# A change to a kernel

A Trainium2 kernel in raw Bass. Each change is traced through the code before it is run; then its result is given, and at the end why.

## The inputs

The reference program's inputs, by name, type and shape:

~~~text
x: float32 [8, 64, 1024]
ctx_2048: float32 [8, 1601, 1024]
mask_BxSx4224_bf0: bool [8, 64, 2112]
L0_xattn_wq: float32 [1024, 1024]
L0_xattn_wk: float32 [1024, 1024]
L0_xattn_wv: float32 [1024, 1024]
L0_xattn_wo: float32 [1024, 1024]
L0_attn_w_qkv: float32 [3072, 1024]
L0_attn_w_out: float32 [1024, 1024]
L0_ffn_Wg: float32 [8, 1024, 1024]
L0_ffn_Wu: float32 [8, 1024, 1024]
L0_ffn_Wd: float32 [8, 1024, 1024]
L0_ffn_Wr: float32 [1024, 8]
L0_ffn_temperature: float32 [1]
~~~

## The kernel

This version passes the check below. Parts that the changes do not touch are left out, as marked.

~~~python
import concourse.bass as bass
from concourse import mybir
from contextlib import ExitStack
F32 = mybir.dt.float32
F32R = mybir.dt.float32r
BF16 = mybir.dt.bfloat16
I32 = mybir.dt.int32
ALU = mybir.AluOpType
ACT = mybir.ActivationFunctionType
AX = mybir.AxisListType
P = 128
B, QL, D, KV = 8, 64, 1024, 1601
C = D // P
TOK = B * QL
TT = TOK // P
H, DH = 16, 64
NE, F = 8, 1024
HALF = 512
UNIT = 2048
RING = 4
# ... lines 21 to 36 left out
O_QK = 0
O_V = O_QK + 16
O_WO = O_V + 8
# ... lines 40 to 49 stand in the diff
SCALE = 1.0 / 32.0
HEAD_SCALE = 0.125
CENTER = 0.36787944117144233
LOWER = 0.21231792754821915
UPPER = 0.5
def released():
    silent, table = 0, []
    def unit(sem, value):
        nonlocal silent
        if sem is None:
            silent += 1
            sem, value = "unit_used", silent
        table.append((sem, value))
# ... lines 63 to 91 left out
class Steps:
    def __init__(self, engine, sem):
        self.engine, self.sem, self.n, self.k, self.i, self.per = engine, sem, 0, 0, 0, 0
    def done(self, ins):
        ins.then_inc(self.sem, 1)
        self.k += 1
# ... lines 98 to 104 left out
def perceiver_block(nc, x_d, ctx_d, keys_d, tail_d, w_d, wr_d, temp_d, ident_d, rope_d, route_d, count_d, out_d):
    with ExitStack() as ctx:
        def sb(name, shape, dt=F32):
            return ctx.enter_context(nc.sbuf_tensor(name, shape, dt))
# ... lines 109 to 113 left out
        x_norm_d = nc.dram_tensor("x_norm", (TOK, D), F32).ap()
        ps = ctx.enter_context(nc.psum_tensor("ps", [P, 8, HALF], F32))
# ... lines 116 to 118 left out
        xq = sb("xq", [P, (B + 1) * C * QL])
        act_hi = sb("act_hi", [P, C, TOK], F32R)
        act_lo = sb("act_lo", [P, C, TOK], F32R)
        ident = sb("ident", [P, P])
        ident = ident[:, :]
        wr_hi = sb("wr_hi", [P, C, NE], F32R)
        wr_lo = sb("wr_lo", [P, C, NE], F32R)
        eps = sb("eps", [P, 1])
        stats = sb("stats", [P, TT, 2, 6])
        mv = sb("mv", [P, TT, 2])
        std = sb("std", [P, TT])
        rstd = sb("rstd", [P, TT])
# ... lines 131 to 137 stand in the diff
        x_reloaded = sem("x_reloaded")
        x_mid_stored = sem("x_mid_stored")
        x_mid_loaded = [sem(f"x_mid_loaded{t}") for t in range(TT)]
# ... lines 141 to 150 left out
        dve_step = sem("dve_step")
# ... lines 152 to 154 left out
        xn_ready = sem("xn_ready")
# ... lines 156 to 199 left out
        count_loaded = sem("count_loaded")
# ... lines 201 to 208 left out
        list_ready = sem("list_ready")
        target_ready = sem("target_ready")
        gathered = [sem(f"gathered{n}") for n in range(NT)]
# ... lines 212 to 217 left out
        y_done = sem("y_done")
        scattered = sem("scattered")
        pool_passed = sem("pool_passed")
        meta_ready = sem("meta_ready")
        with ExitStack() as phase:
            def pb(name, shape, dt=F32):
                return phase.enter_context(nc.sbuf_tensor(name, shape, dt))
# ... lines 225 to 230 left out
            cols = pb("cols", [QL, 4, 2])
# ... lines 232 to 247 left out
        with ExitStack() as phase:
            with ExitStack() as early:
                def eb(name, shape, dt=F32):
                    return early.enter_context(nc.sbuf_tensor(name, shape, dt))
                rows = eb("rows", [P, NT, D])
                y = eb("y", [P, NT, D])
                sel = eb("sel", [P, TT, CAP], BF16)
                token_w = eb("token_w", [P, TT, ITEMS, LIST], BF16)
                item_list = eb("item_list", [P, TT, LIST], BF16)
                listed = eb("listed", [P, NT, LIST])
                slot_token = eb("slot_token", [P, NT])
                slot_w = eb("slot_w", [P, NT])
                source = eb("source", [P, NT], I32)
                target = eb("target", [P, 2, NT], I32)
                target_w = eb("target_w", [P, NT])
                count_b = eb("count_b", [P, 3, P], BF16)
                member_b = eb("member_b", [P, TT * NE], BF16)
# ... lines 265 to 270 stand in the diff
            route_c = pb("route_c", [P, ROUTE])
            places = route_c[:, 0:CAP]
            expert_ids = route_c[:, CAP:CAP + NE]
            earlier_expert = route_c[:, CAP + NE:CAP + NE + NE * NE]
# ... lines 275 to 280 stand in the diff
                return qkt[:, :, :].rearrange("p (s c) n -> p s (c n)", s=2)[:, t - 2, :]
            return (xn1 if n == 0 else xn2)[:, t % 2, :]
        v = x
# ... lines 284 to 286 left out
        assert len(free) == U_FFN + NE * PER_EXPERT
        block = ctx.enter_context(nc.Block())
        @block.sync
        def _(sp):
            def load(k, src, per=0, i=0, dst=None):
                if k >= RING:
                    sp.wait_ge(lo_done, k - RING + 1 + per * i)
                sp.dma_start(raw[:, k % RING, :] if dst is None else dst, src).then_inc(landed[k % RING], 16)
            def load_keys(k, b, per=0, i=0, first=False):
# ... lines 296 to 299 left out
                if first:
                    for s in range(2):
                        sp.wait_ge(kv_stored[s], 16 * 8)
                sp.dma_start(view[:, :, KTAIL:], new_k_d[:, :, bass.ds(b * QL, QL)]).then_inc(new_landed, 16)
            def load_values(k, b, per=0, i=0):
# ... lines 305 to 308 left out
                sp.dma_start(raw[0:QL, (k + 6) % RING, D:2 * D],
                             new_v_d[bass.ds(b * QL, QL), :]).then_inc(new_landed, 16)
            for t in range(TT):
                sp.dma_start(x[:, t, :], x_d[t * P:(t + 1) * P, :]).then_inc(x_loaded[t], 16)
                if t == 0:
                    sp.dma_start(ident, ident_d).then_inc(ident_loaded, 16)
            for k in range(RING):
                load(k, w_d[k])
            sp.dma_start(wr_raw[:, :, :], wr_d).then_inc(router_loaded, 16)
            sp.dma_start(temp, temp_d).then_inc(temp_loaded, 16)
# ... lines 319 to 325 left out
            with sp.Fori(0, 3) as i:
# ... lines 327 to 329 left out
                    load_values(k + 7, 2 * i + (s + 1), 2 * PER_BATCH, i)
            load_values(k0 + 7 * PER_BATCH, B - 1)
            with sp.Fori(0, (U_FFN + NE * PER_EXPERT - U_WO) // RING) as i:
# ... lines 333 to 339 stand in the diff
                    for k in range(PER_EXPERT):
                        load(U_FFN + NE * PER_EXPERT + k, w_d[PER_EXPERT * e + (W_FFN + k)], PER_EXPERT, j)
        @block.gpsimd
        def _(pool):
# ... lines 344 to 357 left out
            pool.dma_start(x_mid_d, xq[:, 0:TT * D]).then_inc(x_mid_stored, 16)
            pool.wait_ge(x_mid_stored, 16)
            for t in range(TT):
                pool.wait_ge(ho_ready, t + 1)
                pool.dma_start(x[:, t, :], x_mid_d[:, t * D:(t + 1) * D]).then_inc(x_mid_loaded[t], 16)
# ... lines 363 to 365 left out
            for t in range(TT):
                pool.wait_ge(xn_ready, 2 * TT + t + 1)
                pool.dma_start(x_norm_d[t * P:(t + 1) * P, :], xn_rows(2, t)).then_inc(x_norm_stored, 16)
            pool.dma_start(out_d.rearrange("(t p) d -> p t d", p=P), x[:, :, :]).then_inc(scattered, 16)
            def gather(e):
                pool.wait_ge(list_ready, e + 1)
# ... lines 372 to 379 stand in the diff
                    for n in range(NT):
                        pool.wait_ge(y_done, 4 * e + (2 * g + n + 2))
# ... lines 382 to 389 stand in the diff
                if e + 1 < NE:
                    gather(e + 1)
# ... lines 392 to 398 stand in the diff
                    scatter(j + NE)
                    pool.wait_ge(scattered, 64 * j + (64 * (NE + 1) + 16))
        TURN_BANK = 2
        LIST_BANK = 5
        FIRST_BANK = 7
        Y_BANK = (6, 2)
# ... lines 405 to 418 left out
        def _(act):
            def split(k, per=0, i=0, kind=None, used=None):
# ... lines 421 to 426 left out
                elif k >= RING:
                    name, value = free[k - RING + per]
                    grows = free[k - RING + 2 * per][1] - value
                    act.wait_ge(release[name], grows * i + (value - grows) if per else value)
                act.activation(part(hi, k, kind), part(raw, k, kind), ACT.Copy).then_inc(hi_done, 1)
# ... lines 432 to 434 left out
            def transposed_hi(n, t):
                for h in range(2):
                    j = 2 * t + h
                    act.wait_ge(ln_turned, 2 * TT * n + j + 1)
                    act.activation(act_hi[:, 4 * h:4 * h + 4, t * P:(t + 1) * P],
                                   ps[:, LN_BANK + j % 4, :].rearrange("p (c n) -> p c n", c=4),
                                   ACT.Copy).then_inc(ln_hi, 1)
# ... lines 442 to 455 left out
            act.activation(wr_hi[:, :, :], wr_raw[:, :, :], ACT.Copy).then_inc(wr_hi_done, 1)
            for k in range(U_Q, U_KEYS0):
                split(k + AHEAD)
            def q_hi(s, b, i=0):
                if s >= 2:
                    act.wait_ge(s_ready, 4 * (s - 1) + 8 * i)
                act.activation(qs[:, s % 2, :, 0:QL], q[:, b, :, :], ACT.Copy).then_inc(q_hi_done, 1)
            def score_rows(s, j, i=0):
# ... lines 464 to 468 left out
                act.activation(lorow[:, j % 2, 0:w], ps[QL:P, j, 0:w], ACT.Copy).then_inc(lorow_ready, 1)
# ... lines 470 to 473 left out
            def ot_hi(s, b, i=0):
                act.wait_ge(ot_ready, s + 1 + 2 * i)
                act.activation(act_hi[:, :, bass.ds(b * QL, QL)], ps[:, 6, :].rearrange("p (c n) -> p c n", c=C),
                               ACT.Copy).then_inc(ot_hi_done, 1)
            def step(s, i=0, loop=False, nxt=True):
                per = 2 * PER_BATCH if loop else 0
                k0 = U_KEYS0 + 7 + PER_BATCH * s
                for pos in range(0 if nxt else 7, PER_BATCH):
# ... lines 482 to 492 left out
                    if pos == (4 if nxt else 7):
                        if not nxt:
                            ot_hi(s - 1, s - 1)
                        for h, (a, e) in enumerate(((0, 8), (8, NCH))):
                            act.wait_ge(pt_ready, 2 * s + h + 1 + 4 * i)
                            act.activation(pt[:, a:e, 0:QL],
                                           ps[:, 4 + h, 0:(e - a) * QL].rearrange("p (k n) -> p k n", n=QL),
                                           ACT.Copy).then_inc(pt_hi_done, 1)
# ... lines 501 to 504 left out
                    if pos == 13:
                        act.wait_ge(o_ready, s + 1 + 2 * i)
                        act.activation(olo[:, :], ps[QL:P, 6:8, :].rearrange("p a n -> p (a n)"),
                                       ACT.Copy).then_inc(olo_ready, 1)
# ... lines 509 to 530 left out
            def v_copy(n):
# ... lines 532 to 535 left out
                act.activation(v[:, t, g * HALF:(g + 1) * HALF], ps[:, n % 2, :], ACT.Copy).then_inc(v_copied, 1)
            def heads_t(t):
                for w in range(2):
                    act.wait_ge(tq_ready, 2 * t + w + 1)
                    act.activation(qkt[:, C * w:C * (w + 1), :].rearrange("p c n -> p (c n)"),
                                   ps[:, TQ_BANK + 2 * w:TQ_BANK + 2 * w + 2, :].rearrange("p a n -> p (a n)"),
                                   ACT.Copy).then_inc(tq_evac, 1)
# ... lines 543 to 545 left out
            def heads_p(t):
                act.wait_ge(hpt_ready, t + 1)
                for a in range(2):
                    for b in range(2):
                        heads_a = pth[b * QL:(b + 1) * QL, :, :].rearrange("p (m a) n -> p m a n", a=2)[:, :, a, :]
                        act.activation(heads_a, ps[a * QL:(a + 1) * QL, P_BANK[t]:P_BANK[t] + 2, :]
                                       .rearrange("p k (j n) -> p (k j) n", n=P)
                                       [:, :, b * QL:(b + 1) * QL], ACT.Copy).then_inc(hpt_evac, 1)
            def heads_hi(t):
                act.wait_ge(ho_ready, t + 1)
                act.activation(act_hi[:, :, t * P:(t + 1) * P].rearrange("p c (b n) -> p b c n", b=2),
                               ps[:, HO_BANK:HO_BANK + 2, :].rearrange("p b (c n) -> p b c n", c=C),
                               ACT.Copy).then_inc(ho_hi, 1)
# ... lines 559 to 591 left out
            act.activation(small[:, 14, 29:30], eps[:, :], ACT.Exp).then_inc(y_done, 1)
            act.wait_ge(z_ready, 1)
            act.activation(small[:, 1, :], small[:, 0, :], ACT.Exp, scale=-1.0).then_inc(ez_ready, 1)
            act.wait_ge(dist_ready, 1)
            act.activation(small[:, 5, :], small[:, 4, :], ACT.Exp, scale=-1.0 / 0.1).then_inc(edist_ready, 1)
            act.activation(small[:, 6, :], small[:, 4, :], ACT.Exp, scale=-1.0 / 0.3).then_inc(edist_ready, 1)
            def turned_hi(e):
# ... lines 599 to 605 stand in the diff
                    for k in range(AHEAD):
                        split(u0 + k, PER_EXPERT, e)
                    turned_hi(e)
                for k in range(PER_EXPERT):
                    if more or k + AHEAD < PER_EXPERT:
                        split(u0 + k + AHEAD, PER_EXPERT, e, used=(gu_ready, 8 * e + 1) if k == 0 else None)
                    if k < 8:
                        act.wait_ge(gu_ready, 8 * e + (k + 1))
                        act.activation(silu[:, k % 2, :], ps[:, k % 2, 0:CAP], ACT.Silu).then_inc(silu_done, 1)
                    if k == 7 and more:
                        turned_hi(e + 1)
                    if k in (9, 11):
                        g = (k - 9) // 2
# ... lines 619 to 632 stand in the diff
        @block.vector
        def _(dve):
            steps = Steps(dve, dve_step)
            def split(k, per=0, i=0, kind=None):
                dve.wait_ge(hi_done, k + 1 + per * i)
                dve.tensor_tensor(part(lo, k, kind), part(raw, k, kind), part(hi, k, kind),
                                  ALU.subtract).then_inc(lo_done, 1)
            def moments(t):
                for h in range(2):
                    steps.done(dve.bn_stats(stats[:, t, h, :], x[:, t, h * HALF:(h + 1) * HALF]))
                steps.wait()
                dve.bn_aggr(mv[:, t, :], stats[:, t, :, :].rearrange("p h n -> p (h n)")).then_inc(stats_ready, 1)
            def normalise(n, t):
# ... lines 646 to 650 left out
                dve.tensor_scalar(xn_rows(n, t), x[:, t, :], mv[:, t, 0:1], rstd[:, t:t + 1],
                                  ALU.subtract, ALU.mult).then_inc(xn_ready, 1)
            def transposed_lo(n, t):
                for h in range(2):
                    j = 2 * t + h
                    to = (slice(None), slice(4 * h, 4 * h + 4), slice(t * P, (t + 1) * P))
                    dve.wait_ge(ln_hi, 2 * TT * n + j + 1)
                    dve.tensor_tensor(act_lo[to], ps[:, LN_BANK + j % 4, :].rearrange("p (c n) -> p c n", c=4),
                                      act_hi[to], ALU.subtract).then_inc(ln_lo, 1)
# ... lines 660 to 672 left out
            dve.tensor_tensor(wr_lo[:, :, :], wr_raw[:, :, :], wr_hi[:, :, :], ALU.subtract).then_inc(wr_split, 1)
# ... lines 674 to 696 left out
            def q_lo(s, b, i=0):
                dve.wait_ge(q_hi_done, s + 1 + 2 * i)
                dve.tensor_tensor(qs[:, s % 2, :, QL:P], q[:, b, :, :], qs[:, s % 2, :, 0:QL],
                                  ALU.subtract).then_inc(q_split, 1)
            def score_add(s, j, i=0):
# ... lines 702 to 707 left out
                dve.tensor_tensor(S[0:QL, s % 2, at:at + w], ps[0:QL, j, 0:w], lorow[:, j % 2, 0:w],
                                  ALU.add).then_inc(s_evac, 1)
            def row_max(s, i=0):
# ... lines 711 to 713 left out
                dve.tensor_scalar(nb[:, s % 2:s % 2 + 1], mx[:, s % 2:s % 2 + 1], -SCALE, None,
                                  ALU.mult).then_inc(negmax_ready, 1)
            def ot_lo(s, b, i=0):
                dve.wait_ge(ot_hi_done, s + 1 + 2 * i)
                dve.tensor_tensor(act_lo[:, :, bass.ds(b * QL, QL)], ps[:, 6, :].rearrange("p (c n) -> p c n", c=C),
                                  act_hi[:, :, bass.ds(b * QL, QL)], ALU.subtract).then_inc(ot_split, 1)
            def step(s, i=0, loop=False, nxt=True):
                per = 2 * PER_BATCH if loop else 0
                k0 = U_KEYS0 + 7 + PER_BATCH * s
                for pos in range(0 if nxt else 7, PER_BATCH):
# ... lines 724 to 734 left out
                    if pos == (4 if nxt else 7):
                        if not nxt:
                            ot_lo(s - 1, s - 1)
                        for h, (a, e) in enumerate(((0, 8), (8, NCH))):
                            dve.wait_ge(pt_hi_done, 2 * s + h + 1 + 4 * i)
                            dve.tensor_tensor(pt[:, a:e, QL:P],
                                              ps[:, 4 + h, 0:(e - a) * QL].rearrange("p (k n) -> p k n", n=QL),
                                              pt[:, a:e, 0:QL], ALU.subtract).then_inc(pt_split, 1)
# ... lines 743 to 746 left out
                    if pos == 13:
                        dve.wait_ge(olo_ready, s + 1 + 2 * i)
                        dve.tensor_tensor(O[:, :], ps[0:QL, 6:8, :].rearrange("p a n -> p (a n)"), olo[:, :],
                                          ALU.add).then_inc(o_evac, 1)
# ... lines 751 to 753 left out
                        dve.tensor_scalar(O[:, :], O[:, :], rinv[:, s % 2:s % 2 + 1], None,
                                          ALU.mult).then_inc(o_norm, 1)
# ... lines 756 to 775 left out
            def add(base, out, bank, g, t):
                dve.wait_ge(out_ready, out + g * TT + t + 1)
                to = x[:, t, g * HALF:(g + 1) * HALF]
                dve.tensor_tensor(to, ps[:, bank, :], to, ALU.add).then_inc(evacuated, 1)
# ... lines 780 to 798 left out
            def rope(g, t, i):
                n = 4 * g + t
                bank = 4 * g + t
# ... lines 802 to 812 left out
                dve.tensor_tensor(qk[:, t, bass.ds(i * D + g * HALF, HALF)], a, b, ALU.add).then_inc(evacuated, 1)
# ... lines 814 to 821 left out
            def heads_scores(t):
                dve.wait_ge(hs_ready, t + 1)
                s3 = sc[:, t % 2, :].rearrange("p (h n) -> p h n", n=DH)
                dve.scalar_tensor_tensor(out=s3, in0=ps[:, S_BANK:S_BANK + 2, :].rearrange("p a (c n) -> p (a c) n", n=DH),
                                         scalar=HEAD_SCALE, in1=mask_t.unsqueeze(1).to_broadcast([P, H, DH]),
                                         op0=ALU.mult, op1=ALU.add).then_inc(hs_used, 1)
# ... lines 828 to 830 left out
                dve.tensor_tensor(s3, s3, hmx.unsqueeze(2).to_broadcast([P, H, DH]),
                                  ALU.subtract).then_inc(hs_shifted, 1)
            def heads_norm(t):
# ... lines 834 to 839 left out
                dve.tensor_tensor(s3, s3, hinv.unsqueeze(2).to_broadcast([P, H, DH]),
                                  ALU.mult).then_inc(hp_ready, 1)
            def heads_out(t):
                dve.wait_ge(ho_hi, t + 1)
                to = [a[:, :, t * P:(t + 1) * P].rearrange("p c (b n) -> p b c n", b=2) for a in (act_lo, act_hi)]
                dve.tensor_tensor(to[0], ps[:, HO_BANK:HO_BANK + 2, :].rearrange("p b (c n) -> p b c n", c=C), to[1],
                                  ALU.subtract).then_inc(ho_split, 1)
# ... lines 847 to 876 left out
            def sm3(j):
                return small[:, j, :].rearrange("p (t e) -> p t e", e=NE)
            def dep(ins):
                steps.done(ins)
                steps.wait()
# ... lines 882 to 887 left out
            for j, column in enumerate((token_p, token_t)):
                steps.done(dve.tensor_copy(token_w[:, :, :, j], column.unsqueeze(2).to_broadcast([P, TT, ITEMS])))
            dep(dve.reciprocal(temp, temp))
            dve.wait_ge(logits_ready, 1)
            dve.tensor_scalar(sm(0), ps[:, LOGITS_BANK, 0:TT * NE], temp, None, ALU.mult).then_inc(z_ready, 1)
            dve.wait_ge(ez_ready, 1)
            dep(dve.tensor_scalar(sm(2), sm(1), 1.0, None, ALU.add))
            dep(dve.reciprocal(sm(3), sm(2)))
            steps.done(dve.tensor_scalar(sm(8), sm(3), -1.0, CENTER, ALU.mult, ALU.add))
            dep(dve.tensor_scalar(sm(7), sm(3), LOWER, None, ALU.is_ge))
# ... lines 898 to 904 stand in the diff
            steps.done(dve.tensor_tensor(larger, other, own, ALU.is_lt))
            steps.wait()
            steps.done(dve.scalar_tensor_tensor(out=sm(7), in0=sm(3), scalar=UPPER, in1=sm(7),
                                                op0=ALU.is_le, op1=ALU.mult))
            dep(dve.tensor_tensor(equal, equal, earlier_expert.rearrange("p (e j) -> p e j", j=NE).unsqueeze(1)
                                  .to_broadcast([P, TT, NE, NE]), ALU.mult))
            steps.done(dve.tensor_reduce(small[:, 10, 0:TT], sm3(7), AX.X, ALU.max))
            dep(dve.tensor_tensor(larger, larger, equal, ALU.max))
            steps.done(dve.tensor_scalar(small[:, 10, TT:2 * TT], small[:, 10, 0:TT], 0.5, None, ALU.is_lt))
            dep(dve.tensor_reduce(sm3(11), larger, AX.X, ALU.add))
            none = small[:, 10, TT:2 * TT].unsqueeze(2).to_broadcast([P, TT, NE])
            dep(dve.scalar_tensor_tensor(out=sm3(13), in0=sm3(11), scalar=2.0, in1=none, op0=ALU.is_lt, op1=ALU.mult))
            dep(dve.tensor_tensor(sm(0), sm(7), sm(13), ALU.max))
# ... lines 918 to 920 left out
            dep(dve.tensor_tensor(sm3(1), later3, token_id.unsqueeze(2).to_broadcast([P, TT, NE]), ALU.add))
            dep(dve.tensor_tensor(sm3(2), rank3, sm3(1), ALU.subtract))
            dep(dve.tensor_tensor(sm3(2), sm3(2), sm3(0), ALU.mult))
# ... lines 924 to 935 stand in the diff
            dep(dve.tensor_tensor(sm(5), sm(5), sm(6), ALU.add))
            dep(dve.tensor_reduce(small[:, 14, 0:TT], sm3(5), AX.X, ALU.add))
            dep(dve.tensor_scalar(small[:, 14, 0:TT], small[:, 14, 0:TT], 1e-8, None, ALU.max))
# ... lines 939 to 986 stand in the diff
                for t in range(TT):
                    dve.tensor_scalar(sel[:, t, :], places, item_slot[:, t, of], None,
                                      ALU.is_equal).then_inc(sel_built, 1)
                dve.tensor_copy(item_list[:, :, :], token_w[:, :, of, :].rearrange("p t a k -> p t (a k)"))\
# ... lines 991 to 1012 stand in the diff
                    for k in range(AHEAD):
                        split(u0 + k, PER_EXPERT, e)
                    build_list(e, bass.ds(e, 1))
# ... lines 1016 to 1018 left out
                for k in range(PER_EXPERT):
                    if more or k + AHEAD < PER_EXPERT:
                        split(u0 + k + AHEAD, PER_EXPERT, e)
                    if k < 8:
# ... lines 1023 to 1028 left out
                        dve.tensor_tensor(h_lo[:, k, :], silu[:, k % 2, :], h_hi[:, k, :],
                                          ALU.subtract).then_inc(h_split, 1)
                    if k == 1 and more:
                        build_list(e + 1, bass.ds(e + 1, 1))
                    if k == 3 and more:
                        take_list(e + 1)
                    if k == 7 and more:
                        turned_lo(e + 1)
                    if k == 8 and not more and not first:
                        overflow()
            turned_lo(0)
            with dve.Fori(0, NE - 1) as e:
                steps.loop(e, 22)
# ... lines 1042 to 1048 stand in the diff
                    item(j + NE, U_FFN, True, False)
                    steps.end(0)
        @block.tensor
        def _(pe):
            def unit_ready(k, per=0, i=0):
                pe.wait_ge(lo_done, k + 1 + per * i)
            def three(out, a_hi, a_lo, b_hi, b_lo, first, last):
                pe.matmul(out, a_hi, b_hi, start=first, stop=False)
                pe.matmul(out, a_hi, b_lo, start=False, stop=False)
                return pe.matmul(out, a_lo, b_hi, start=False, stop=last)
# ... lines 1059 to 1079 left out
            def projection(u0, base, first_bank=4, per=0, i=0, out_per=0, before=lambda half, t: None):
                for g in range(2):
                    bank = (first_bank + 4 * g) % 8
                    for half in range(2):
# ... lines 1084 to 1086 left out
                        for t in range(TT):
# ... lines 1088 to 1091 left out
                            for c in range(4):
                                cc = 4 * half + c
                                rows = slice(t * P, (t + 1) * P)
                                cols = slice(c * HALF, (c + 1) * HALF)
# ... lines 1096 to 1101 left out
            def chunk(u0, out, g, t, bank):
                for half in range(2):
                    k = u0 + 2 * g + half
                    unit_ready(k)
                    for c in range(4):
                        cc = 4 * half + c
                        rows = slice(t * P, (t + 1) * P)
                        cols = slice(c * HALF, (c + 1) * HALF)
# ... lines 1110 to 1122 left out
            def score_block(s, u, i=0, per=0):
# ... lines 1124 to 1135 left out
                for c in range(n):
                    cc = 4 * (u % 2) + c
# ... lines 1138 to 1144 left out
            def turned(out, rows, after_wait):
# ... lines 1146 to 1290 left out
            def logits(t):
                pe.wait_ge(ln_lo, 4 * TT + 2 * t + 2)
                rows = slice(t * P, (t + 1) * P)
# ... lines 1294 to 1349 left out
                ins = pe.matmul(ps[:, 1, TT * NE:TT * NE + NE], ones_b, member[:, t, :],
                                start=(t == 0), stop=(t == TT - 1))
            ins.then_inc(rank_ready, 1)
# ... lines 1353 to 1366 stand in the diff
                pe.wait_ge(list_ready, e + 1)
                for n in range(NT):
                    pe.wait_ge(gathered[n], 16 * e + 16)
# ... lines 1370 to 1377 stand in the diff
                    pe.wait_ge(y_done, 4 * e + 1)
                    list_item(e)
                    turn_rows(e)
# ... lines 1381 to 1396 left out
                if more:
                    pe.wait_ge(y_done, 4 * e + 1)
                    turn_rows(e + 1)
                for g in range(2):
                    for half in range(2):
# ... lines 1402 to 1404 left out
                        elif half == 0 and more:
                            pe.wait_ge(xg_done, 4 * e + 8)
                        if half == 0:
                            pe.wait_ge(y_done, 4 * e + 1)
                        unit_ready(k, PER_EXPERT, e)
# ... lines 1410 to 1418 stand in the diff
                        if half == 0:
                            ins.then_inc(unit_used, 1)
            pe.wait_ge(sel_built, TT)
            first_list(LIST_BANK, slice(0, 2), token_w[:, :, 0, :]).then_inc(index_summed, 1)
            pe.wait_ge(sel_built, TT + 1)
            first_list(FIRST_BANK, slice(2, LIST), item_list).then_inc(list_summed, 1)
            turn_rows(0)
            with pe.Fori(0, NE - 1) as e:
# ... lines 1427 to 1433 stand in the diff
def kernel(**inputs):
    import numpy as np
    import concourse.bacc as _bacc
    from concourse.bass_utils import run_bass_kernel_spmd as _run
    g = {k: np.asarray(v) for k, v in inputs.items()}
    def stationary(w):
        return w.reshape(C, P, -1, P).transpose(2, 1, 0, 3).reshape(-1, P, D)
    def pairs(a, b):
        return np.stack([a, b], axis=2).reshape(-1, P, UNIT)
    def moving(w):
# ... lines 1444 to 1473 left out
    count = np.ones((P, 2 * P), np.float32)
# ... lines 1475 to 1495 left out
~~~

## The check

Each version is built for the chip and then run in the instruction-level simulator with its race detector on. The run must end, and the outputs must be finite and agree with the reference within bounds. A version can fail by a data race, a semaphore race, a deadlock, NaN or inf, wrong values, a read of memory that it has not written, or a refusal by the build. The simulator fills memory that was never written with NaN and refuses most reads of bytes that still belong to an earlier tile.

## Change 1, to the kernel above

~~~diff
--- before.py
+++ after.py
@@ -40,10 +40,12 @@
 O_QKV = O_WO + 8
 O_WOUT = O_QKV + 24
 E_WOUT = O_WOUT - 8
-CAP = 256
-NT = CAP // P
-ITEMS = 2 * NE
-assert NT * P == CAP and 2 * CAP == TOK
+CAP = 240
+NT = 2
+R = CAP // NT
+MORE = 2 * NE
+ITEMS = NE + MORE
+assert R <= P and 3 * CAP >= TOK
 ROPE = 3 * DH
 LIST = 5
 ROUTE = CAP + NE + NE * NE + 3 * TT
@@ -131,7 +133,7 @@
         small = sb("small", [P, 15, TT * NE])
         item_w = sb("item_w", [P, TT, ITEMS])
         item_slot = sb("item_slot", [P, TT, ITEMS])
-        meta = sb("meta", [P, 1 + NE], I32)
+        meta = sb("meta", [P, 1 + MORE], I32)
         x = xq[:, 0:TT * D].rearrange("p (t d) -> p t d", t=TT)
         q = xq[:, :].rearrange("p (b c n) -> p b c n", b=B + 1, c=C)
         x_loaded = [sem(f"x_loaded{t}") for t in range(TT)]
@@ -265,6 +267,7 @@
             pb("qk_space", [P, TT, 2 * D])
             h_hi = pb("h_hi", [P, C, CAP], F32R)
             h_lo = pb("h_lo", [P, C, CAP], F32R)
+            pb("front_end", [P, 4 * D - 2 * C * CAP])
             count_c = pb("count_c", [P, 2 * P])
             earlier, ones = count_c[:, 0:P], count_c[:, P:2 * P]
             earlier_b, later_b, ones_b = (count_b[:, j, :] for j in range(3))
@@ -275,6 +278,7 @@
             token_id, token_p, token_t = (route_c[:, CAP + NE + NE * NE + j * TT:CAP + NE + NE * NE + (j + 1) * TT]
                                           for j in range(3))
         silu = xq[:, TT * D:TT * D + 2 * CAP].rearrange("p (s n) -> p s n", s=2)
+        spare = xq[:, TT * D:TT * D + 2 * TT * NE * NE].rearrange("p (s n) -> p s n", s=2)
         xg = act_hi
         def xn_rows(n, t):
             if n == 2 and t >= 2:
@@ -333,7 +337,7 @@
                 for k in range(RING):
                     load(U_WO + k, w_d[4 * i + (U_KEYS0 + k)], RING, i)
             sp.wait_ge(meta_ready, 1)
-            more = sp.value_load(meta[0:1, 0:1], min_val=0, max_val=NE)
+            more = sp.value_load(meta[0:1, 0:1], min_val=0, max_val=MORE)
             with sp.If(more > 0):
                 with sp.Fori(0, more) as j:
                     e = sp.value_load(meta[0:1, bass.ds(j + 1, 1)], min_val=0, max_val=NE - 1)
@@ -372,8 +376,8 @@
                 pool.sem_inc(pool_passed, 1)
                 pool.wait_ge(x_norm_stored, 16 * TT)
                 for n in range(NT):
-                    pool.indirect_dma_start(rows[:, n, :], None, x_norm_d,
-                                            bass.IndirectOffsetOnAxis(ap=source[:, n:n + 1], axis=0))\
+                    pool.indirect_dma_start(rows[0:R, n, :], None, x_norm_d,
+                                            bass.IndirectOffsetOnAxis(ap=source[0:R, n:n + 1], axis=0))\
                         .then_inc(gathered[n], 16)
             def scatter(e):
                 for g in range(2):
@@ -382,8 +386,8 @@
                         pool.sem_inc(pool_passed, 1)
                         pool.wait_ge(scattered, 16)
                         pool.indirect_dma_start(out_d.rearrange("t (g d) -> (t g) d", g=2),
-                                                bass.IndirectOffsetOnAxis(ap=target[:, g, n:n + 1], axis=0),
-                                                y[:, n, g * HALF:(g + 1) * HALF], None, compute_op=ALU.add)\
+                                                bass.IndirectOffsetOnAxis(ap=target[0:R, g, n:n + 1], axis=0),
+                                                y[0:R, n, g * HALF:(g + 1) * HALF], None, compute_op=ALU.add)\
                             .then_inc(scattered, 16)
             gather(0)
             for e in range(NE):
@@ -392,7 +396,7 @@
                 scatter(e)
             pool.wait_ge(scattered, 64 * NE + 16)
             pool.wait_ge(meta_ready, 1)
-            more = pool.value_load(meta[0:1, 0:1], min_val=0, max_val=NE)
+            more = pool.value_load(meta[0:1, 0:1], min_val=0, max_val=MORE)
             with pool.If(more > 0):
                 with pool.Fori(0, more) as j:
                     gather(j + NE)
@@ -599,7 +603,7 @@
                 for b in range(4):
                     act.wait_ge(rows_turned, 4 * e + (b + 1))
                     act.activation(xg[:, 2 * b:2 * b + 2, 0:CAP],
-                                   ps[:, TURN_BANK + b, :].rearrange("p (c n) -> p c n", c=2),
+                                   ps[:, TURN_BANK + b, 0:2 * CAP].rearrange("p (c n) -> p c n", c=2),
                                    ACT.Copy).then_inc(xg_hi, 1)
             def item(e, u0, first, more):
                 if first:
@@ -619,14 +623,14 @@
                         act.wait_ge(target_ready, e + 1)
                         for n in range(NT):
                             act.wait_ge(y_ready, 4 * e + (2 * g + n + 1))
-                            act.activation(y[:, n, g * HALF:(g + 1) * HALF], ps[:, Y_BANK[g] + n, :], ACT.Copy,
-                                           scale=target_w[:, n:n + 1]).then_inc(y_done, 1)
+                            act.activation(y[0:R, n, g * HALF:(g + 1) * HALF], ps[0:R, Y_BANK[g] + n, :], ACT.Copy,
+                                           scale=target_w[0:R, n:n + 1]).then_inc(y_done, 1)
             turned_hi(0)
             with act.Fori(0, NE - 1) as e:
                 item(e, U_FFN, False, True)
             item(NE - 1, U_FFN, False, False)
             act.wait_ge(meta_ready, 1)
-            more = act.value_load(meta[0:1, 0:1], min_val=0, max_val=NE)
+            more = act.value_load(meta[0:1, 0:1], min_val=0, max_val=MORE)
             with act.If(more > 0):
                 with act.Fori(0, more) as j:
                     item(j + NE, U_FFN, True, False)
@@ -898,7 +902,7 @@
             dve.scalar_tensor_tensor(out=sm(4), in0=sm(3), scalar=CENTER, in1=sm(8),
                                      op0=ALU.subtract, op1=ALU.max).then_inc(dist_ready, 1)
             dve.wait_ge(dist_ready, 1)
-            larger, equal = (silu[:, j, :].rearrange("p (t e j) -> p t e j", e=NE, j=NE) for j in range(2))
+            larger, equal = (spare[:, j, :].rearrange("p (t e j) -> p t e j", e=NE, j=NE) for j in range(2))
             other = sm3(4).unsqueeze(2).to_broadcast([P, TT, NE, NE])
             own = sm3(4).unsqueeze(3).to_broadcast([P, TT, NE, NE])
             steps.done(dve.tensor_tensor(equal, other, own, ALU.is_le))
@@ -924,12 +928,13 @@
             dep(dve.tensor_tensor(item_slot[:, :, 0:NE], sm3(1), sm3(2), ALU.add))
             for t in range(TT):
                 dve.tensor_scalar(sel[:, t, :], places, item_slot[:, t, 0:1], None, ALU.is_equal).then_inc(sel_built, 1)
-            count, number, has = (small[:, 12, j * NE:(j + 1) * NE] for j in range(3))
+            count = small[:, 12, 0:NE]
+            number, has = (small[:, 9, j * MORE:(j + 1) * MORE] for j in range(2))
             dve.tensor_copy(count, ps[:, 1, TT * NE:TT * NE + NE]).then_inc(routed, 1)
             dve.wait_ge(index_summed, 1)
-            dep(dve.tensor_copy(listed[:, :, 0:2], ps[:, LIST_BANK, 0:NT * 8].rearrange("p (n k) -> p n k", k=8)
+            dep(dve.tensor_copy(listed[0:R, :, 0:2], ps[0:R, LIST_BANK, 0:NT * 8].rearrange("p (n k) -> p n k", k=8)
                                 [:, :, 0:2]))
-            dve.tensor_tensor(source[:, :], listed[:, :, 0], listed[:, :, 1], ALU.add).then_inc(list_ready, 1)
+            dve.tensor_tensor(source[0:R, :], listed[0:R, :, 0], listed[0:R, :, 1], ALU.add).then_inc(list_ready, 1)
             dve.wait_ge(edist_ready, 2)
             steps.done(dve.tensor_tensor(sm(5), sm(5), sm(7), ALU.mult))
             dep(dve.tensor_tensor(sm(6), sm(6), sm(13), ALU.mult))
@@ -939,48 +944,53 @@
             dep(dve.reciprocal(small[:, 14, TT:2 * TT], small[:, 14, 0:TT]))
             dep(dve.tensor_tensor(sm3(5), sm3(5), small[:, 14, TT:2 * TT].unsqueeze(2).to_broadcast([P, TT, NE]),
                                   ALU.mult))
-            def three_parts(items):
-                w, rest = item_w[:, :, items], sm3(1)
+            def three_parts(items, rest):
+                w = item_w[:, :, items]
                 dep(dve.tensor_copy(token_w[:, :, items, 2], w))
                 dep(dve.tensor_tensor(rest, w, token_w[:, :, items, 2], ALU.subtract))
                 dep(dve.tensor_copy(token_w[:, :, items, 3], rest))
                 dep(dve.tensor_tensor(token_w[:, :, items, 4], rest, token_w[:, :, items, 3], ALU.subtract))
             dep(dve.tensor_copy(item_w[:, :, 0:NE], sm3(5)))
-            three_parts(slice(0, NE))
+            three_parts(slice(0, NE), sm3(1))
             dve.tensor_copy(item_list[:, :, :], token_w[:, :, 0:1, :].rearrange("p t a k -> p t (a k)"))\
                .then_inc(sel_built, 1)
             dve.wait_ge(list_summed, 1)
-            dep(dve.tensor_copy(listed[:, :, 2:LIST], ps[:, FIRST_BANK, 0:NT * 8].rearrange("p (n k) -> p n k", k=8)
+            dep(dve.tensor_copy(listed[0:R, :, 2:LIST], ps[0:R, FIRST_BANK, 0:NT * 8].rearrange("p (n k) -> p n k", k=8)
                                 [:, :, 2:LIST]))
             def slot_values():
-                steps.done(dve.tensor_tensor(slot_token[:, :], listed[:, :, 0], listed[:, :, 1], ALU.add))
-                dep(dve.tensor_tensor(slot_w[:, :], listed[:, :, 3], listed[:, :, 4], ALU.add))
-                dep(dve.tensor_tensor(slot_w[:, :], slot_w[:, :], listed[:, :, 2], ALU.add))
+                steps.done(dve.tensor_tensor(slot_token[0:R, :], listed[0:R, :, 0], listed[0:R, :, 1], ALU.add))
+                dep(dve.tensor_tensor(slot_w[0:R, :], listed[0:R, :, 3], listed[0:R, :, 4], ALU.add))
+                dep(dve.tensor_tensor(slot_w[0:R, :], slot_w[0:R, :], listed[0:R, :, 2], ALU.add))
             slot_values()
             def overflow():
                 dve.wait_ge(routed, 1)
-                dep(dve.tensor_scalar(has, count, float(CAP), None, ALU.is_gt))
+                for a in range(2):
+                    steps.done(dve.tensor_scalar(has[:, a * NE:(a + 1) * NE], count, float(CAP * (a + 1)), None, ALU.is_gt))
                 dep(dve.memset(number[:, 0:1], 0.0))
-                for e in range(NE - 1):
-                    dep(dve.tensor_tensor(number[:, e + 1:e + 2], number[:, e:e + 1], has[:, e:e + 1], ALU.add))
-                one = small[:, 6:8, :].rearrange("p a (x e) -> p (a x) e", e=NE)
-                for j in range(NE):
-                    steps.done(dve.scalar_tensor_tensor(out=one[:, j, :], in0=number, scalar=float(j), in1=has,
-                                                        op0=ALU.is_equal, op1=ALU.mult))
+                for j in range(MORE - 1):
+                    dep(dve.tensor_tensor(number[:, j + 1:j + 2], number[:, j:j + 1], has[:, j:j + 1], ALU.add))
+                one, both = (spare[:, j, :].rearrange("p (x a e) -> p x a e", a=2, e=NE) for j in range(2))
+                for j in range(MORE):
+                    steps.done(dve.scalar_tensor_tensor(out=one[:, j, :, :].rearrange("p a e -> p (a e)"), in0=number,
+                                                        scalar=float(j), in1=has, op0=ALU.is_equal, op1=ALU.mult))
+                over = small[:, 2:4, :].rearrange("p b (t e) -> p b t e", e=NE)
+                for a in range(2):
+                    steps.done(dve.tensor_scalar(over[:, a, :, :], item_slot[:, :, 0:NE], float(CAP * (a + 1)), None,
+                                                 ALU.subtract))
                 steps.wait()
-                over = small[:, 3, :].rearrange("p (t e) -> p t e", e=NE)
-                dep(dve.tensor_scalar(over, item_slot[:, :, 0:NE], float(CAP), None, ALU.subtract))
-                both = small[:, 8:10, :].rearrange("p a (x e) -> p (a x) e", e=NE)
-                for src, to in ((sm3(5), item_w), (over, item_slot)):
-                    for t in range(TT):
-                        dep(dve.tensor_tensor(both, one, src[:, t:t + 1, :].to_broadcast([P, NE, NE]), ALU.mult))
-                        dep(dve.tensor_reduce(to[:, t, NE:ITEMS], both, AX.X, ALU.add))
-                    if to is item_w:
-                        three_parts(slice(NE, ITEMS))
-                dep(dve.tensor_tensor(both, one, expert_ids.unsqueeze(1).to_broadcast([P, NE, NE]), ALU.mult))
-                dep(dve.tensor_reduce(small[:, 10, 1:NE + 1], both, AX.X, ALU.add))
+                def chosen(out, value):
+                    dep(dve.tensor_tensor(both, one, value, ALU.mult))
+                    dep(dve.tensor_reduce(out, both.rearrange("p x a e -> p x (a e)"), AX.X, ALU.add))
+                def for_all(row):
+                    return row.unsqueeze(1).unsqueeze(1).to_broadcast([P, MORE, 2, NE])
+                for t in range(TT):
+                    chosen(item_w[:, t, NE:ITEMS], for_all(sm3(5)[:, t, :]))
+                three_parts(slice(NE, ITEMS), small[:, 0:2, :].rearrange("p a (b x) -> p (a b) x", x=MORE))
+                for t in range(TT):
+                    chosen(item_slot[:, t, NE:ITEMS], over[:, :, t, :].unsqueeze(1).to_broadcast([P, MORE, 2, NE]))
+                chosen(small[:, 10, 1:MORE + 1], for_all(expert_ids))
                 dep(dve.tensor_reduce(small[:, 10, 0:1], has, AX.X, ALU.add))
-                dve.tensor_copy(meta[:, :], small[:, 10, 0:NE + 1]).then_inc(meta_ready, 1)
+                dve.tensor_copy(meta[:, :], small[:, 10, 0:MORE + 1]).then_inc(meta_ready, 1)
                 dve.wait_ge(meta_ready, 1)
             def build_list(e, of):
                 dve.wait_ge(list_summed, e)
@@ -991,22 +1001,22 @@
                    .then_inc(sel_built, 1)
             def take_list(e):
                 dve.wait_ge(list_summed, e + 1)
-                dep(dve.tensor_copy(listed[:, :, :], ps[:, LIST_BANK, 0:NT * 8].rearrange("p (n k) -> p n k", k=8)
+                dep(dve.tensor_copy(listed[0:R, :, :], ps[0:R, LIST_BANK, 0:NT * 8].rearrange("p (n k) -> p n k", k=8)
                                     [:, :, 0:LIST]))
                 dve.wait_ge(rows_turned, 4 * e)
-                dve.tensor_tensor(source[:, :], listed[:, :, 0], listed[:, :, 1], ALU.add).then_inc(list_ready, 1)
+                dve.tensor_tensor(source[0:R, :], listed[0:R, :, 0], listed[0:R, :, 1], ALU.add).then_inc(list_ready, 1)
                 slot_values()
             def take_target(e):
                 dve.wait_ge(scattered, 64 * e + 16)
                 for g in range(2):
-                    steps.done(dve.tensor_scalar(target[:, g, :], slot_token[:, :], 2.0, float(g), ALU.mult, ALU.add))
+                    steps.done(dve.tensor_scalar(target[0:R, g, :], slot_token[0:R, :], 2.0, float(g), ALU.mult, ALU.add))
                 steps.wait()
-                dve.tensor_copy(target_w[:, :], slot_w[:, :]).then_inc(target_ready, 1)
+                dve.tensor_copy(target_w[0:R, :], slot_w[0:R, :]).then_inc(target_ready, 1)
             def turned_lo(e):
                 for b in range(4):
                     dve.wait_ge(xg_hi, 4 * e + (b + 1))
                     dve.tensor_tensor(xg[:, 2 * b:2 * b + 2, CAP:2 * CAP],
-                                      ps[:, TURN_BANK + b, :].rearrange("p (c n) -> p c n", c=2),
+                                      ps[:, TURN_BANK + b, 0:2 * CAP].rearrange("p (c n) -> p c n", c=2),
                                       xg[:, 2 * b:2 * b + 2, 0:CAP], ALU.subtract).then_inc(xg_done, 1)
             def item(e, u0, first, more):
                 if first:
@@ -1042,7 +1052,7 @@
                 item(e, U_FFN, False, True)
                 steps.end(NE - 1)
             item(NE - 1, U_FFN, False, False)
-            more = dve.value_load(meta[0:1, 0:1], min_val=0, max_val=NE)
+            more = dve.value_load(meta[0:1, 0:1], min_val=0, max_val=MORE)
             with dve.If(more > 0):
                 with dve.Fori(0, more) as j:
                     steps.loop(j, 22)
@@ -1353,14 +1363,14 @@
             def first_list(bank, cols, moving):
                 for n in range(NT):
                     for t in range(TT):
-                        ins = pe.matmul(ps[:, bank, 8 * n + cols.start:8 * n + cols.stop],
-                                        sel[:, t, n * P:(n + 1) * P], moving[:, t, cols], start=(t == 0), stop=(t == TT - 1))
+                        ins = pe.matmul(ps[0:R, bank, 8 * n + cols.start:8 * n + cols.stop],
+                                        sel[:, t, n * R:(n + 1) * R], moving[:, t, cols], start=(t == 0), stop=(t == TT - 1))
                 return ins
             def list_item(e):
                 pe.wait_ge(sel_built, (TT + 1) * e + (TT + 1))
                 for n in range(NT):
                     for t in range(TT):
-                        ins = pe.matmul(ps[:, LIST_BANK, 8 * n:8 * n + LIST], sel[:, t, n * P:(n + 1) * P],
+                        ins = pe.matmul(ps[0:R, LIST_BANK, 8 * n:8 * n + LIST], sel[:, t, n * R:(n + 1) * R],
                                         item_list[:, t, :], start=(t == 0), stop=(t == TT - 1))
                 ins.then_inc(list_summed, 1)
             def turn_rows(e):
@@ -1370,8 +1380,8 @@
                 for b in range(4):
                     for c in range(2):
                         for n in range(NT):
-                            ins = pe.transpose(ps[:, TURN_BANK + b, c * CAP + n * P:c * CAP + (n + 1) * P],
-                                               rows[:, n, (2 * b + c) * P:(2 * b + c + 1) * P], ident)
+                            ins = pe.transpose(ps[:, TURN_BANK + b, c * CAP + n * R:c * CAP + (n + 1) * R],
+                                               rows[0:R, n, (2 * b + c) * P:(2 * b + c + 1) * P], ident[0:R, 0:R])
                     ins.then_inc(rows_turned, 1)
             def item(e, u0, first, more):
                 if first:
@@ -1410,9 +1420,9 @@
                         for n in range(NT):
                             for c in range(4):
                                 cc = 4 * half + c
-                                rows_of = slice(n * P, (n + 1) * P)
+                                rows_of = slice(n * R, (n + 1) * R)
                                 cols = slice(c * HALF, (c + 1) * HALF)
-                                ins = three(ps[:, Y_BANK[g] + n, :], h_hi[:, cc, rows_of], h_lo[:, cc, rows_of],
+                                ins = three(ps[0:R, Y_BANK[g] + n, :], h_hi[:, cc, rows_of], h_lo[:, cc, rows_of],
                                             hi[:, k % RING, cols], lo[:, k % RING, cols], cc == 0, cc == C - 1)
                             if half == 1:
                                 ins.then_inc(y_ready, 1)
@@ -1427,7 +1437,7 @@
                 item(e, U_FFN, False, True)
             item(NE - 1, U_FFN, False, False)
             pe.wait_ge(meta_ready, 1)
-            more = pe.value_load(meta[0:1, 0:1], min_val=0, max_val=NE)
+            more = pe.value_load(meta[0:1, 0:1], min_val=0, max_val=MORE)
             with pe.If(more > 0):
                 with pe.Fori(0, more) as j:
                     item(j + NE, U_FFN, True, False)
~~~

### Trace

1. The diff, in order.
 - Constants: CAP 256 to 240, NT=2, R=120, MORE=16, ITEMS 16 to 24.
 - `meta` becomes 17 wide; `item_w`, `item_slot` and `token_w` grow with ITEMS.
 - `front_end` pad is added after `h_lo`.
 - `spare`, a second view of the `xq` tail, is added.
 - SP, Pool, ACT, DVE and PE: `max_val=MORE`.
 - Gather and scatter: `rows`, `source`, `target`, `y` on partitions 0:R.
 - ACT/DVE `TURN_BANK + b` reads become `0:2 * CAP`; `y` evacuation uses 0:R.
 - `larger`, `equal` move from `silu` to `spare`.
 - `count` stays in `small` row 12; `number`, `has` move to row 9, 16 wide each.
 - `listed`, `slot_token`, `slot_w`, `source`, `target`, `target_w` on 0:R.
 - `three_parts` takes `rest`; `overflow` is rewritten for two extra items per expert.
 - PE lists, transposes and down projection use R columns or rows.

2. Views of `xq`. Its width is 9·8·64 = 4608, and TT·D = 4096, leaving 512. `silu` needs 480; `spare` needs 2·4·64 = 512 and ends at 4608 exactly. A `spare` half is 256 = 4·8·8, so `larger` and `equal` fit, which a 240-wide `silu` half would not. Its range is that of the old 512-wide `silu`, so no new byte of `xq` is touched during routing.

3. Memory. `h_hi` and `h_lo` shrink from 4096 to 3840 words together; `front_end` is 4096 − 3840 = 256 words, so `count_c` keeps its offset after `qk_space`. The early tiles share the bytes of `qk_space`: 8192 + 8192 + 1920 (`sel`) + 960 (`token_w`) + 40 + 40 + 8 + 8 + 8 + 16 + 8 + 768 + 64 = 20224 bytes, under 32768. Would tiles after `sel` cross into another 8192-byte token slice? They begin at 18304 and end near 20.2 KB, still in the third slice, as before (20032). Outside, growth is 128 + 128 + 32 − 64 bytes; the full total cannot be formed, but the change is small.

4. Lists. `sel[:, t, n * R:(n + 1) * R]` gives columns 0:120 and 120:240 of a 240-wide tile. The matmul has K=128 and M=120 and writes `ps[0:R, bank, 8 * n...]`. Reads are `ps[0:R, ...]` into `listed[0:R]`, then `source[0:R]`, `slot_token[0:R]`, `slot_w[0:R]`, `target[0:R]` and `target_w[0:R]`. Is a partition 120..127 read anywhere? The gather takes `source[0:R, n:n + 1]`, the scatter `target[0:R, g, n:n + 1]` and `y[0:R]`, ACT `scale=target_w[0:R]`, the transpose `rows[0:R]`. None of these reads the unwritten eight.

5. Transposes. Input is [120, 128], identity is `ident[0:R, 0:R]`, output is [128, 120] at `c * CAP + n * R`: starts 0, 120, 240, 360, end 480, inside a 512-word bank. The reader splits `0:480` as c=2 by 240, which matches the write. `xg` = `act_hi` is 512 wide: hi in 0:240, lo in 240:480. The stationary slice `h_hi[:, cc, rows_of]` is 120 columns, output `ps[0:R, ...]`; the three terms and accumulation flags are unchanged. The Trainium skill says a 120-partition write rounds to all four quadrants for the written bits; both groups keep their own bank, so nothing else is disturbed.

6. Slot arithmetic. `sm3(1)` becomes later + token id, and `item_slot` becomes rank for a chosen token, otherwise that sum. For an unchosen token, later chosen + own index = total chosen + unchosen before it, so slots form a permutation of 0..511. The main item takes 0..239, a=0 takes 240..479, a=1 takes 480..511. Thus 3·240 covers 512.
 What of the third item's slots 32..239? No token matches, so list sums are 0: source token 0, weight 0. The Trainium skill warns that repeated indices in one accumulating scatter lose additions. Token 0 would be such a repeated index there. That item exists only if `count > 480`, i.e. one expert has more than 480 of 512 tokens. The printed test `LOWER <= p <= UPPER`, plus a fallback for tokens with no expert, makes that an extreme case, but input data are not printed. The risk is conditional, not certain.

7. `overflow` indices. `has[0:8]` is count > 240, `has[8:16]` count > 480. `number[:, 0:1]` is 0; the loop j=0..14 fills 1..15 with `dep` after each, so each read follows a completed write. `one[:, j]` is 16 wide: (2, 8) flattened, matching `number` and `has`. The `spare` half is 16·2·8 = 256, exact. For j=0 the first set bit is chosen; for j=15 only if all 16 are set.
 `over` is `small` rows 2:4, with a as row; `rest` is rows 0:2 reshaped to (4, 16). They do not overlap, and neither touches row 5 (weights), 9 or 12. Row 9 no longer collides with `both`, which left row 8:10 for `spare`.

8. Operand shapes. `for_all` makes [P, 16, 2, 8] with two zero steps; `over[:, :, t, :].unsqueeze(1)` has steps 0, 32, 1. Each has three free dims, as routing's [P, TT, NE, NE] operands have; the skill's three-dimension tensor_tensor layout accommodates them. `tensor_reduce` takes [P, 16, 16] and gives [P, 16] into `item_w[:, t, 8:24]`. `three_parts` then has [P, 4, 16] on every side. `meta` copies `small[:, 10, 0:17]`; 1..16 come from `chosen`, 0 from `has`.

9. `one` and `both` now lie over `silu`. Can ACT still write or DVE still read it? `overflow()` runs at `k == 8` of the last static item. The k=7 `h_lo` instruction reading `silu` precedes it on DVE, and ACT's last `silu` write of that item is k=7, which feeds that read. The wait for `silu_done` lies in left-out lines. `overflow` waits on its own later steps before the first `one` write, and DVE is strict FIFO. The next ACT `silu` write comes in an overflow item, after `act.wait_ge(meta_ready, 1)`; that increment follows every read of `spare`. This closes in both directions.

10. DVE ordering inside. `has` writes, then `dep(memset)` waits for all three. The `one` and `over` writes are followed by `steps.wait()` before `chosen`. Each `chosen` waits after the multiply and after the reduce, so `both` is not overwritten early. `three_parts` comes after all `item_w` reduces. All these steps are in straight-line code; the 22 steps per loop pass are unchanged, because `take_list`, `slot_values` and `take_target` keep their counts.

11. Counts and left-out code. Per item, `gathered` rises 16 each, `scattered` 64, `y_done` 4, `rows_turned` 4, as before; dynamic items index up to 8 + 15 = 23 < 24, and `meta` up to 16 < 17. The gate and up matmuls and the host's `places` columns are left out; their use of CAP cannot be seen. `ps[:, k % 2, 0:CAP]` and the `xg` split are consistent with CAP throughout.

12. Weighing. No certain fault was found. Step 6 is conditional on an extreme load. The riskiest new access is `one`/`both` over `silu`, closed by DVE order before it and `act.wait_ge(meta_ready, 1)` after it. The forecast is a pass, with the left-out CAP uses and the third-item duplicates as the remaining risk.

Verdict before the run: it passes the check (chance of passing: 77 in 100).

### Result

The version passed the check. It also gave the right result on a Trainium2 chip.

## Why change 1 passed

A near version failed with a data race:

~~~text
RaceCondition: Single-core race (core 0)
WRITE(qkt) without proper synchronization with prior op WRITE(count_c) that updates count_loaded to 16, but this WRITE only waited on count_loaded >= 0. The prior op is SDMA packets on SWDGE queue 0 (qPoolDynamic) engines 0,1,2,3,4,5,6,7,8,9,10,11,12,13,14,15 (#24 on engine 0).
Prior Instruction I-695 :  PL DMACopy out=[dt.float32@count_c_set:[[256, 128], [1, 256]]] in=[dt.float32@count_set:[[256, 128], [1, 256]]] queue=qPoolDynamic mode=Copy oob_is_err=True cce_op=AluOpType.bypass single_packet=False ant_dge_precooked=False  update:S[count_loaded]+=16
[cut]
~~~

From that version to this one:

~~~diff
--- before.py
+++ after.py
@@ -268,4 +268,5 @@
             h_hi = pb("h_hi", [P, C, CAP], F32R)
             h_lo = pb("h_lo", [P, C, CAP], F32R)
+            pb("front_end", [P, 4 * D - 2 * C * CAP])
             count_c = pb("count_c", [P, 2 * P])
             earlier, ones = count_c[:, 0:P], count_c[:, P:2 * P]
~~~

The easiest place to break was the placement of `count_c`. Before the change, `h_hi` and `h_lo` together held 2·8·256 = 4096 words per partition. At `CAP = 240` they hold 2·8·240 = 3840. Tiles made after them would therefore start 256 words (1024 bytes) earlier.

The line that prevents this is `pb("front_end", [P, 4 * D - 2 * C * CAP])`, which takes exactly 4096 − 3840 = 256 words. `count_c` then starts at its earlier offset.

The near version differs only by lacking that line. Its message names the pair: instruction I-695, the Pool DMA that fills `count_c` and raises `count_loaded` by 16, and a later WRITE of `qkt` that had waited only for `count_loaded >= 0`. So `count_c`, 256 words wide, had moved onto bytes of `qkt`. The printed code writes `qkt` in ACT's `heads_t` and, through `xn_rows(2, t)`, in DVE's `normalise`; the message as printed does not say which instruction is meant. The declaration of `qkt` is left out, so the overlap is known from the message alone.

The rule comes from the message and the code: a write to bytes that an earlier DMA writes must be ordered after that DMA's completion, for example by a wait on its completion semaphore. The Trainium skill likewise makes that semaphore the sign that DMA data has landed. Here the pad removes the overlap, so no new wait is needed.

The trace in hindsight. Step 3 decided it: "`count_c` keeps its offset after `qk_space`", with 4096 − 3840 = 256 words, is the protection the near version lacks. The trace did not say what a shifted `count_c` would hit, and step 12 ranked `one`/`both` over `silu` as the riskiest access instead.



Steps 6, 9 and 11 rested partly on left-out lines: the rank, the `silu_done` wait and other uses of `CAP`. The pass shows that none of these broke the tested run. It does not settle the duplicate token 0 targets of step 6, because nothing printed shows a run with `count > 480`. That case is not run as far as shown.

To carry over. When a constant shrinks tiles in a hand-laid SBUF phase, recompute the offset of every tile allocated after them. Check whether an early DMA into a moved tile now shares bytes with another buffer whose writer does not wait for that DMA.
